# A change to a kernel

A Trainium2 kernel in raw Bass. Each change is traced through the code before it is run; then its result is given, and at the end why.

## The inputs

From the reference program:

~~~python
kernel_name = 'mk_dlrm_tower_d1_rec_r8_31a26a'
~~~

The reference program's inputs, by name, type and shape:

~~~text
r_dense: float32 [2048, 128]
ids: int32 [2048, 26]
tbl_0: float32 [12500, 128]
tbl_1: float32 [12500, 128]
tbl_2: float32 [1000, 128]
tbl_3: float32 [1250, 128]
tbl_4: float32 [12500, 128]
tbl_5: float32 [12500, 128]
tbl_6: float32 [1000, 128]
tbl_7: float32 [1000, 128]
tbl_8: float32 [1250, 128]
tbl_9: float32 [12500, 128]
tbl_10: float32 [1000, 128]
tbl_11: float32 [125000, 128]
tbl_12: float32 [12500, 128]
tbl_13: float32 [12500, 128]
tbl_14: float32 [1250, 128]
tbl_15: float32 [12500, 128]
tbl_16: float32 [1000, 128]
tbl_17: float32 [12500, 128]
tbl_18: float32 [1250, 128]
tbl_19: float32 [1000, 128]
tbl_20: float32 [1000, 128]
tbl_21: float32 [1000, 128]
tbl_22: float32 [1000, 128]
tbl_23: float32 [1000, 128]
tbl_24: float32 [1000, 128]
tbl_25: float32 [1000, 128]
W_top1: float32 [479, 512]
b_top1: float32 [512]
W_top2: float32 [512, 256]
b_top2: float32 [256]
W_top3: float32 [256, 1]
~~~

## The kernel

This version passes the check below. Parts that the changes do not touch are left out, as marked.

~~~python
from contextlib import ExitStack
import concourse.bass as bass
from concourse import mybir
F32 = mybir.dt.float32
F32R = mybir.dt.float32r
F16 = mybir.dt.float16
I32 = mybir.dt.int32
U32 = mybir.dt.uint32
ALU = mybir.AluOpType
ACT = mybir.ActivationFunctionType
# ... lines 11 to 17 stand in the diff
def plan(table_rows):
    nt = len(table_rows)
    least = min(table_rows)
    small = [f for f in range(nt) if table_rows[f] == least]
    first = ONEHOT - 7
    onehot = sorted(small[-7:] + small[:first])
    runs = []
    for n in range(nt + 1):
        if n - 1 in onehot:
            continue
# ... lines 28 to 32 left out
def pair_weight_pieces(nv, half, per_chunk):
    def triu(n, m):
        return n * nv - n * (n + 1) // 2 + m - n - 1
    pieces = []
    for m in range(nv - 1):
        pieces.append((triu(m, m + 1), min(half, nv - 1 - m), m // per_chunk, m % per_chunk * half, 1))
    for n in range(half):
        pieces.append((triu(n, nv - half + n), 1, (nv - 1) // per_chunk, (nv - 1) % per_chunk * half + n, 1))
        m = nv - half + n
        while m < nv - 1:
            cnt = min(nv - 1 - m, per_chunk - m % per_chunk)
# ... lines 44 to 46 left out
def dlrm_tower(nc, r_dense, ids, tables, W1, b1, W2, b2, W3, out):
    B, NT = ids.shape
    D = r_dense.shape[1]
    F1, F2 = W1.shape[1], W2.shape[1]
    NV = NT + 1
    HALF = (NV - 1) // 2
    PAIRS = NV * HALF
    TILES = B // P
    UNITS = TILES // 2
    END = UNITS - 1
    Q = 2 * P
    NJ, NI = 4, P // 4
    PER = NI // BLOCKS
    F1C, F2C = F1 // P, F2 // P
    PC = -(-PAIRS // P)
# ... lines 62 to 68 stand in the diff
    place = {n: i for i, n in enumerate(flat)}
    dense_round = [r for r in range(NR) if 0 in rounds[r]][0]
    V = tables[onehot[0]].shape[0]
    CH = 8
    VP = V // CH
    VP16 = VP // 16 * 16
    assert VP * CH == V and VP <= P and V <= 2048 and D == P and F1C == 4 and F2C == 2 and K % 2 == 0
    assert NV % 2 == 1 and MC * PC == NV and KP <= P and 2 * PER * NV <= 512 and dense_round == NR - 1
    w1_pieces = pair_weight_pieces(NV, HALF, MC)
    STORED = 16 * NJ
    SHUFFLED = 16 * (PC + 1)
    WEIGHTS = 16 * (len(w1_pieces) + 5)
    dots = nc.dram_tensor("dots", (2, NV, NV, Q), F32, kind="Internal").ap()
    dots_last = nc.dram_tensor("dots_last", (2, NV, NV, P), F32, kind="Internal").ap()
    ids_rows = nc.dram_tensor("ids_rows", (UNITS, K, Q), F16, kind="Internal").ap()
    with ExitStack() as ctx:
# ... lines 85 to 88 left out
        def sem(name):
            return ctx.enter_context(nc.semaphore(name))
        T = sb("T", [P, 3, P, NV], F32)
        tab_hi = sb("tab_hi", [P, K, CH, D], F32R)
        tab_lo = sb("tab_lo", [P, K, CH, D], F32R)
        hot = sb("hot", [P, 2, CH, Q], F32R)
        rows = sb("rows", [P, 2, len(flat), D], F32)
        gram = sb("gram", [P, 2, NV, Q // NJ], F32)
        pairs = sb("pairs", [P, 2, PC, Q], F32)
        dense = sb("dense", [P, 2, Q], F32)
        w1 = sb("w1", [P, PC + 1, F1], F32)
        w2 = sb("w2", [P, F1C, F2], F32)
        w3 = sb("w3", [P, F2C], F32)
        bias1 = sb("bias1", [P, F1C], F32)
        bias2 = sb("bias2", [P, F2C], F32)
        h1 = sb("h1", [P, F1C, Q], F32)
        h2 = sb("h2", [P, F2C, 2, P], F32)
        y = sb("y", [P, TILES], F32)
        ids_all = sb("ids_all", [P, TILES, NT], I32)
        ids_first = sb("ids_first", [P, NT], I32)
        ids_near = sb("ids_near", [P, 2, K, Q], F16)
# ... lines 110 to 121 stand in the diff
        ids_first_landed = sem("ids_first_landed")
        ids_landed = sem("ids_landed")
        dense_landed = [sem(f"dense_landed{l}") for l in range(2)]
# ... lines 125 to 131 stand in the diff
        dots_last_stored = [sem(f"dots_last_stored{l}") for l in range(2)]
        shuffled_last = [[sem(f"shuffled_last{l}_{c}") for c in range(PC)] for l in range(2)]
        stored = sem("stored")
        ident_zero = sem("ident_zero")
        ident_ready = sem("ident_ready")
        ident_half_ready = sem("ident_half_ready")
        minus_row_ready = sem("minus_row_ready")
        ids_hot_ready = sem("ids_hot_ready")
        ids_turned = sem("ids_turned")
        ids_t_ready = sem("ids_t_ready")
        ids_spread = sem("ids_spread")
        ids_relative = sem("ids_relative")
        top_ready = sem("top_ready")
        hi_ready = sem("hi_ready")
        lo_ready = sem("lo_ready")
        hot_ready = sem("hot_ready")
        hot_looked = sem("hot_looked")
        turned = sem("turned")
        look_free = sem("look_free")
        dense_ready = sem("dense_ready")
        gram_done = sem("gram_done")
        gram_free = sem("gram_free")
        l1_done = sem("l1_done")
        h1_ready = sem("h1_ready")
        l2_done = sem("l2_done")
        h2_ready = sem("h2_ready")
        l3_done = sem("l3_done")
        y_ready = sem("y_ready")
        ids_v = ids.rearrange("(p t) f -> p t f", p=P)
        dense_v = r_dense.rearrange("(p t) d -> p t d", p=P)
        def second(u):
            return 1 + u % 2
        def T_tile(u, l):
# ... lines 165 to 178 stand in the diff
            order += first_half(u) + second_half(u)
        order += [("turn", END, 1, r) for r in range(NR)]
        use_of = {key: i for i, key in enumerate(order)}
        assert NR == 5 and K == 10 and len(use_of) == len(order) == UNITS * (len(LOOKS) + 2 * NR)
        def bank_of(key):
            return use_of[key] % RING
        def spread_bank(j):
            return [mlp_ps[:, 1].rearrange("p f q -> p (f q)"), gram_ps[:, 0], gram_ps[:, 1],
                    mlp_ps[:, 0].rearrange("p f q -> p (f q)"), look_ps[:, 3]][j]
# ... lines 188 to 193 stand in the diff
            return [mlp_ps[:, 0, 0], mlp_ps[:, 1, 0], gram_ps[:, 0], gram_ps[:, 1]][f][:, 0:P]
        def last_l2(l, f):
            return look_ps[:, 2, f * P:(f + 1) * P] if l == 0 else look_ps[:, 2 + f, 0:P]
        def last_l3(l):
            return look_ps[:, l, 0:1]
        def dots_store(rows_dram, j, first, end):
            at = 64 * (j // 2) + NV * (j % 2)
            return (rows_dram.rearrange("m n (j i) -> m n j i", j=NJ)[:, :, j],
                    gram[at:at + NV, j % 2, :, first:end])
        def pairs_load(rows_dram, c, dst):
            samples, step = rows_dram.shape[2], NV + 1
            count = min(MC, NV - 1 - MC * c)
            src = rows_dram.rearrange("m n s -> (m n s)")[(MC * c * step + 1) * samples:
                                                          ((MC * c + count) * step + 1) * samples]
            src = src.rearrange("(m x) -> m x", m=count)[:, 0:HALF * samples]
            return dst[0:count * HALF], src.rearrange("m (k s) -> m k s", k=HALF)
        def far_load(rows_dram, dst):
            first, step = (NV - HALF) * NV, NV + 1
            return (dst[KP - HALF:KP],
                    rows_dram.rearrange("m n s -> (m n) s")[first:first + (HALF - 1) * step + 1:step])
        def last_pairs(l, c):
            return pairs[0:KP, END % 2, c, l * P:(l + 1) * P]
        block = ctx.enter_context(nc.Block())
# ... lines 217 to 227 stand in the diff
                    sp.wait_ge(turned, NR * (t - 1))
                sp.dma_start(rows[:, l, place[0], :], dense_v[:, t, :]).then_inc(dense_landed[l], 16)
            def load_ids_near(u):
                if u >= 2:
# ... lines 232 to 244 stand in the diff
                    sp.dma_start(bias2[:], b2.rearrange("(c p) -> p c", p=P)).then_inc(weights_landed, 16)
            def shuffle(u):
                if u >= 2:
                    sp.wait_ge(shuffled[u % 2], SHUFFLED * (u // 2))
                sp.wait_ge(gram_free, 2 * BLOCKS * (u + 1))
                for j in range(NJ):
                    sp.dma_start(*dots_store(dots[u % 2], j, 0, 2 * NI)).then_inc(dots_stored, 16)
                if u >= 2:
                    sp.wait_ge(l1_done, 2 * (u - 1))
                sp.wait_ge(dots_stored, STORED * (u + 1))
                for c in range(PC):
                    sp.dma_start(*pairs_load(dots[u % 2], c, pairs[0:KP, u % 2, c])).then_inc(shuffled[u % 2], 16)
                sp.dma_start(*far_load(dots[u % 2], pairs[0:KP, u % 2, PC - 1])).then_inc(shuffled[u % 2], 16)
            def shuffle_last(l, groups, chunks):
                sp.wait_ge(gram_free, BLOCKS * (2 * END + l + 1))
                for j in groups:
                    sp.dma_start(*dots_store(dots_last[l], j, l * NI, (l + 1) * NI)).then_inc(dots_last_stored[l], 16)
                if l == 0:
                    sp.wait_ge(l1_done, 2 * (END - 1))
                sp.wait_ge(dots_last_stored[l], STORED)
                for c in chunks:
                    sp.dma_start(*pairs_load(dots_last[l], c, last_pairs(l, c))).then_inc(shuffled_last[l][c], 16)
                if l == 0:
# ... lines 268 to 295 stand in the diff
            sp.dma_start(out.rearrange("(p t) o -> p (t o)", p=P), y[:]).then_inc(stored, 16)
            sp.wait_ge(stored, 16)
        @block.gpsimd
        def _(pool):
# ... lines 300 to 303 left out
            nc.gpsimd.iota(minus_row[:], pattern=[[0, 1]], base=0, channel_multiplier=-CH,
                           allow_small_or_imprecise_dtypes=True).then_inc(minus_row_ready, 1)
            def gather(t):
                if t == 0:
                    pool.wait_ge(ids_first_landed, 16)
                if t == 1:
                    pool.wait_ge(ids_landed, 16)
                index = ids_first if t == 0 else ids_all[:, t]
# ... lines 312 to 317 stand in the diff
                        pool.indirect_dma_start(
                            rows[:, t % 2, place[n], :], None, tables[n - 1],
                            bass.IndirectOffsetOnAxis(ap=index[:, n - 1:n].bitcast(U32), axis=0),
                        ).then_inc(rows_landed[t % 2][r], 16)
            for t in range(TILES):
                gather(t)
# ... lines 324 to 344 stand in the diff
                if u >= 2:
                    dve.wait_ge(l1_done, 2 * (u - 1))
                dve.wait_ge(look_free, use_of["turn", u, l, dense_round] + 1)
                if u == END:
                    dst = dense[:, u % 2, l * P:(l + 1) * P].rearrange("p (g s i) -> p g s i", g=2, s=2)
                else:
                    dst = dense[:, u % 2].rearrange("p (g s l i) -> p l g s i", g=2, s=2, l=2)[:, l]
                nc.vector.tensor_copy(dst, T_tile(u, l)[:, :, 0].rearrange("p (g i s) -> p g s i", g=2, s=2)
# ... lines 353 to 359 stand in the diff
                    dve.wait_ge(gram_done, BLOCKS * (2 * u + l) + b + 1)
                    first = l * NI + b * PER
                    nc.vector.tensor_copy(gram[:, :, :, first:first + PER],
                                          gram_ps[:, b % 2, 0:2 * PER * NV].rearrange("p (i s n) -> p s n i", s=2, n=NV)
                                          ).then_inc(gram_free, 1)
            nc.vector.memset(ids_hot[:, K * TILES:], 0.0).then_inc(ids_hot_ready, 1)
            dve.wait_ge(ident_ready, 1)
            nc.vector.tensor_copy(ident_half, ident[0:K, 0:K].rearrange("p (k o) -> p k o", o=1).to_broadcast([K, K, P])
                                  ).then_inc(ident_half_ready, 1)
            dve.wait_ge(ids_landed, 16)
            ids_hot_v = ids_hot[:, 0:K * TILES].rearrange("p (t k) -> p t k", k=K)
# ... lines 371 to 393 stand in the diff
            gram_out(END, 0)
            dense_out(END, 1)
            gram_out(END, 1)
# ... lines 397 to 404 stand in the diff
                    "p (k q) -> p k q", k=2), ACT.Identity, bias=minus_row[:VP]).then_inc(ids_relative, 2)
            def make_relative(u):
                act.wait_ge(ids_near_landed[u % 2], 16 * ((u + 1) // 2))
                nc.scalar.activation(ids_near[:VP, u % 2], ids_near[:VP, u % 2], ACT.Identity,
                                     bias=minus_row[:VP]).then_inc(ids_relative, K)
# ... lines 410 to 417 stand in the diff
                    nc.scalar.copy(T_unit(u)[:, :, :, n0], src[:, 0:Q].rearrange("p (l q) -> p l q", l=2)
                                   ).then_inc(look_free, 1)
                else:
                    n1 = onehot[ks[1]] + 1
                    nc.scalar.copy(T_unit(u)[:, :, :, n0:n1 + 1:n1 - n0].rearrange("p l q n -> p n l q"),
                                   src.rearrange("p (n l q) -> p n l q", n=2, l=2)).then_inc(look_free, 1)
            def turn_out(u, l, r):
                n, cnt = rounds[r][0], len(rounds[r])
                act.wait_ge(turned, NR * (2 * u + l) + r + 1)
                if r == dense_round and u > 0:
                    act.wait_ge(dense_ready, 2 * u - 1 + l)
                nc.scalar.copy(T_tile(u, l)[:, :, n:n + cnt].rearrange("p q n -> p n q"),
                               look_ps[:, bank_of(("turn", u, l, r)), 0:cnt * P].rearrange("p (n q) -> p n q", n=cnt)
                               ).then_inc(look_free, 1)
            def h1_out(u, half):
                if u == 0 and half == 0:
                    act.wait_ge(weights_landed, WEIGHTS)
# ... lines 435 to 442 stand in the diff
                if u > 0:
                    act.wait_ge(l3_done, u)
                for f in range(F2C):
                    for g in range(2):
                        relu = nc.scalar.activation(h2[:, f, :, g * 64:(g + 1) * 64].rearrange("p l (i s) -> p s l i", s=2),
                                                    mlp_ps[:, 0, f, g * P:(g + 1) * P].rearrange(
                                                        "p (s l i) -> p s l i", s=2, l=2),
                                                    ACT.Relu, bias=bias2[:, f:f + 1])
                    relu.then_inc(h2_ready, 1)
            def y_out(u):
                act.wait_ge(l3_done, u + 1)
                nc.scalar.copy(y[:, 2 * u:2 * u + 2], mlp_ps[:, 1, 0, 0:2]).then_inc(y_ready, 1)
            def last_h1_out(l):
                for step in range(F1C if l else F1C // 2):
                    act.wait_ge(l1_done, 2 * END + 2 * l + step + 1)
                    for f in ([step] if l else [2 * step, 2 * step + 1]):
                        nc.scalar.activation(h1[:, f, l * P:(l + 1) * P], last_l1(l, f), ACT.Relu,
                                             bias=bias1[:, f:f + 1]).then_inc(h1_ready, 1)
            def last_h2_out(l):
                for f in range(F2C):
                    act.wait_ge(l2_done, UNITS + (f + 1 if l else 0))
                    nc.scalar.activation(h2[:, f, l].rearrange("p (g i s) -> p g s i", g=2, s=2),
                                         last_l2(l, f).rearrange("p (g s i) -> p g s i", g=2, s=2),
                                         ACT.Relu, bias=bias2[:, f:f + 1]).then_inc(h2_ready, 1)
            def last_y_out(l):
                act.wait_ge(l3_done, UNITS + l)
                nc.scalar.copy(y[:, TILES - 2 + l:TILES - 1 + l], last_l3(l)).then_inc(y_ready, 1)
            def last_store(groups):
                act.wait_ge(gram_free, BLOCKS * TILES)
                for j in groups:
                    act.dma_start(*dots_store(dots_last[1], j, NI, 2 * NI)).then_inc(dots_last_stored[1], 16)
            def last_load(chunks):
                act.wait_ge(dots_last_stored[1], STORED)
                for c in chunks:
                    act.dma_start(*pairs_load(dots_last[1], c, last_pairs(1, c))).then_inc(shuffled_last[1][c], 16)
                act.dma_start(*far_load(dots_last[1], last_pairs(1, PC - 1))).then_inc(shuffled_last[1][PC - 1], 16)
# ... lines 479 to 514 stand in the diff
                turn_out(u, 1, 0)
                turn_out(u, 1, 1)
                if u > 1:
                    h2_out(u - 2)
                look_out(u + 1, 0)
                if u + 2 < UNITS:
# ... lines 521 to 531 stand in the diff
                turn_out(u + 1, 0, 1)
# ... lines 533 to 538 stand in the diff
                turn_out(u + 1, 0, 4)
                look_out(u + 1, 5)
# ... lines 541 to 556 stand in the diff
            last_h1_out(1)
            last_h2_out(1)
            last_y_out(1)
        @block.tensor
        def _(pe):
            def take_bank(key):
                if use_of[key] >= RING:
                    pe.wait_ge(look_free, use_of[key] - RING + 1)
# ... lines 565 to 578 stand in the diff
                if r == dense_round:
                    pe.wait_ge(dense_landed[l], 16 * (u + 1))
                pe.wait_ge(rows_landed[l][r], 16 * (len(rounds[r]) - (r == dense_round)) * (u + 1))
                bank = take_bank(("turn", u, l, r))
                for i, n in enumerate(rounds[r]):
                    mm = pe.transpose(look_ps[:, bank, i * P:(i + 1) * P], rows[:, l, place[n], :], ident[:])
                mm.then_inc(turned, 1)
            def products(u, l, b):
                t = 2 * u + l
# ... lines 588 to 594 stand in the diff
                for i in range(b * PER, (b + 1) * PER):
                    for g in range(2):
                        at = (i - b * PER) * 2 * NV
                        mm = pe.matmul(gram_ps[64 * g:64 * g + 2 * NV, b % 2, at:at + 2 * NV], src[:, g, i],
                                       src[:, g, i], start=True, stop=True)
# ... lines 600 to 615 stand in the diff
                                   start=(c == 0), stop=(c == PC))
                    if c == PC and f % 2 == 1:
                        mm.then_inc(l1_done, 1)
            def layer2(u, first, end):
                for i in range(first, end):
                    f, c = i // F1C, i % F1C
                    if i == 0:
                        pe.wait_ge(h1_ready, F1C * (u + 1))
                    mm = pe.matmul(mlp_ps[:, 0, f], w2[:, c, f * P:(f + 1) * P], h1[:, c],
                                   start=(c == 0), stop=(c == F1C - 1))
                    if i == F2C * F1C - 1:
# ... lines 627 to 632 stand in the diff
                                       start=(c == 0), stop=(c == F2C - 1))
                mm.then_inc(l3_done, 1)
            def last_layer1(l):
                def product(f, c, first):
                    if c == PC:
                        rhs, kk = dense[:, END % 2, l * P:(l + 1) * P], P
                    else:
                        pe.wait_ge(shuffled_last[l][c], 32 if c == PC - 1 else 16)
                        rhs, kk = pairs[:KP, END % 2, c, l * P:(l + 1) * P], KP
                    return pe.matmul(last_l1(l, f), w1[:kk, c, f * P:(f + 1) * P], rhs,
                                     start=(c == first), stop=(c == PC - 1))
                pe.wait_ge(dense_ready, 2 * END + l + 1)
                if l == 0:
                    for f in range(F1C):
                        for c in (PC, *range(PC)):
                            mm = product(f, c, PC)
                        if f % 2 == 1:
                            mm.then_inc(l1_done, 1)
                    return
                for f in range(F1C):
                    product(f, PC, PC)
                for c in range(PC):
                    for f in range(F1C):
                        mm = product(f, c, PC)
                        if c == PC - 1:
                            mm.then_inc(l1_done, 1)
            def last_layer2(l):
                for f in range(F2C):
                    for c in range(F1C):
                        if f == 0:
                            pe.wait_ge(h1_ready, F1C * (END + l) + c + 1)
                        mm = pe.matmul(last_l2(l, f), w2[:, c, f * P:(f + 1) * P], h1[:, c, l * P:(l + 1) * P],
                                       start=(c == 0), stop=(c == F1C - 1))
                    if l == 1 or f == F2C - 1:
                        mm.then_inc(l2_done, 1)
            def last_layer3(l):
                for c in range(F2C):
                    pe.wait_ge(h2_ready, F2C * (END + l) + c + 1)
                    mm = pe.matmul(last_l3(l), h2[:, c, l], w3[:, c:c + 1], start=(c == 0), stop=(c == F2C - 1))
                mm.then_inc(l3_done, 1)
            def turn_ids(t, dst):
                return pe.transpose(dst, ids_hot[:, t * K:t * K + P], ident[:])
            pe.wait_ge(ident_ready, 1)
            pe.wait_ge(ids_hot_ready, 4)
            for t in range(2):
                mm = turn_ids(t, mlp_ps[:, 0, 0, t * P:(t + 1) * P])
            mm.then_inc(ids_turned, 1)
            pe.wait_ge(ident_half_ready, 1)
            pe.wait_ge(ids_t_ready, 1)
            for k in range(K):
                mm = pe.matmul(spread_bank(k // 2)[:, k % 2 * Q:(k % 2 + 1) * Q], ident_half[:, k], ids_t[:, 0:Q],
# ... lines 684 to 704 stand in the diff
            for u in range(END):
                if u > 1:
                    layer2(u - 2, 0, 3)
# ... lines 708 to 710 left out
                turn(u, 1, 0)
# ... lines 712 to 715 left out
                turn(u, 1, 1)
                products(u, 0, 3)
                look(u + 1, 0)
# ... lines 719 to 739 left out
                if u > 0:
                    layer1(u - 1, 14, 16)
                look(u + 1, 3)
                turn(u + 1, 0, 2)
                turn(u + 1, 0, 3)
                look(u + 1, 4)
                turn(u + 1, 0, 4)
                look(u + 1, 5)
# ... lines 748 to 750 left out
            turn(END, 1, 0)
            products(END, 0, 1)
            layer2(END - 2, 5, 8)
# ... lines 754 to 766 stand in the diff
            products(END, 1, 1)
            layer2(END - 1, 4, 6)
# ... lines 769 to 776 stand in the diff
            pe.wait_ge(gram_free, BLOCKS * TILES)
            last_layer1(1)
            last_layer2(1)
# ... lines 780 to 796 left out
~~~

## The check

Each version is built for the chip and then run in the instruction-level simulator with its race detector on. The run must end, and the outputs must be finite and agree with the reference within bounds. A version can fail by a data race, a semaphore race, a deadlock, NaN or inf, wrong values, a read of memory that it has not written, or a refusal by the build. The simulator fills memory that was never written with NaN and refuses most reads of bytes that still belong to an earlier tile.

## Change 1, to the kernel above

~~~diff
--- before.py
+++ after.py
@@ -11,7 +11,6 @@
 P = 128
 ONEHOT = 10
 RING = 4
-RAWS = 4
 MAX_ROUND = 4
 LOW_BITS = 12
 BLOCKS = 4
@@ -62,7 +61,10 @@
     MC = NV // PC
     KP = MC * HALF
     K = ONEHOT
-    LOOKS = ((0, 1), (2, 3), (4, 5), (6, 7), (8,), (9,))
+    LOOKS_FIRST = ((1, 0), (3, 2), (5, 4), (6, 7), (8,), (9,))
+    LOOKS = ((0, 2), (4, 6), (7, 8), (9, 1), (3,), (5,))
+    WHOLE = (1, 3, 5)
+    IDS_PLACE = 7
     onehot, rounds = plan([t.shape[0] for t in tables])
     NR = len(rounds)
     flat = [n for r in rounds for n in r]
@@ -110,12 +112,19 @@
         ident = sb("ident", [P, P], F32)
         minus_row = sb("minus_row", [P, 1], F32)
         spare = T[:, 2].rearrange("p q n -> p (q n)")
-        raw = [spare[:, i * CH * D:(i + 1) * CH * D] for i in range(3)] + [h1[:].rearrange("p f q -> p (f q)")]
-        top = [gram[:].rearrange("p s n q -> p (s n q)")[:VP, i * CH * D:(i + 1) * CH * D] for i in range(2)]
-        ids_hot = T[:, 1].rearrange("p q n -> p (q n)")[:, 0:K * (TILES - 1) + P]
-        ident_half = T[:, 1].rearrange("p q n -> p (q n)")[0:K, P * K:2 * P * K].bitcast(F16)[:, 0:P * K].rearrange(
-            "p (k o) -> p k o", k=K)
-        ids_t = pairs[:].rearrange("p a c q -> p (a c q)").bitcast(F16)[0:K, 0:B]
+        ids_hot = spare[:, 2 * CH * D:2 * CH * D + K * (TILES - 1) + P]
+        ident_half = spare[0:K, 5 * CH * D // 2:5 * CH * D // 2 + P * K // 2].bitcast(F16).rearrange("p (k o) -> p k o", k=K)
+        ids_t = rows[:, 1, IDS_PLACE:].rearrange("p n d -> p (n d)").bitcast(F16)[0:K, 0:B]
+        def table_at(region, first):
+            return region[:, first:first + CH * D].rearrange("p (c d) -> p c d", c=CH)
+        gram_flat = gram[:].rearrange("p s n q -> p (s n q)")
+        raw_slots = [table_at(spare, 0), table_at(spare, CH * D), table_at(gram_flat, 2 * CH * D)]
+        whole_raw = [table_at(w1[:].rearrange("p c f -> p (c f)"), 0), table_at(pairs[:].rearrange("p a c q -> p (a c q)"), 0),
+                     table_at(h1[:].rearrange("p f q -> p (f q)"), 0)]
+        in_turn = [k for k in range(K) if k not in WHOLE]
+        raw = [whole_raw[WHOLE.index(k)] if k in WHOLE else raw_slots[in_turn.index(k) % 3] for k in range(K)]
+        top = [table_at(gram_flat, 0), table_at(gram_flat, CH * D),
+               table_at(w2[:].rearrange("p c f -> p (c f)"), 0)]
         look_ps = psum("look_ps", [P, RING, 512], F32)
         gram_ps = psum("gram_ps", [P, 2, 512], F32)
         mlp_ps = psum("mlp_ps", [P, 2, 2, Q], F32)
@@ -125,7 +134,7 @@
         rows_landed = [[sem(f"rows_landed{l}_{r}") for r in range(NR)] for l in range(2)]
         ids_rows_stored = sem("ids_rows_stored")
         ids_near_landed = [sem(f"ids_near_landed{i}") for i in range(2)]
-        raw_landed = [sem(f"raw_landed{i}") for i in range(RAWS)]
+        raw_landed = [sem(f"raw_landed{k}") for k in range(K)]
         weights_landed = sem("weights_landed")
         dots_stored = sem("dots_stored")
         shuffled = [sem(f"shuffled{i}") for i in range(2)]
@@ -165,14 +174,22 @@
             return T[:, l * second(u)]
         def T_unit(u):
             return T[:, 0:second(u) + 1:second(u)]
+        def looks(u):
+            return LOOKS if u else LOOKS_FIRST
+        looked_first = [k for g in LOOKS_FIRST for k in g]
+        looked = [k for g in LOOKS for k in g]
+        def look_count(u, k):
+            return K * u + (looked if u else looked_first).index(k) + 1
+        def split_count(k):
+            return looked.index(k) + 1
         def first_half(u):
             return [("turn", u, 1, 0), ("turn", u, 1, 1), ("look", u + 1, 0), ("turn", u, 1, 2), ("look", u + 1, 1),
                     ("turn", u, 1, 3), ("turn", u, 1, 4), ("look", u + 1, 2)]
         def second_half(u):
             return [("turn", u + 1, 0, 0), ("turn", u + 1, 0, 1), ("look", u + 1, 3), ("turn", u + 1, 0, 2),
                     ("turn", u + 1, 0, 3), ("look", u + 1, 4), ("turn", u + 1, 0, 4), ("look", u + 1, 5)]
-        START = [("look", 0, 0), ("look", 0, 1), ("look", 0, 2), ("turn", 0, 0, 0), ("turn", 0, 0, 1),
-                 ("look", 0, 3), ("turn", 0, 0, 2), ("turn", 0, 0, 3), ("look", 0, 4), ("turn", 0, 0, 4),
+        START = [("look", 0, 0), ("look", 0, 1), ("turn", 0, 0, 0), ("look", 0, 2), ("turn", 0, 0, 1),
+                 ("look", 0, 3), ("turn", 0, 0, 2), ("look", 0, 4), ("turn", 0, 0, 3), ("turn", 0, 0, 4),
                  ("look", 0, 5)]
         order = list(START)
         for u in range(END):
@@ -188,6 +205,8 @@
         def ids_bank(g):
             return [mlp_ps[:, 1].rearrange("p f q -> p (f q)"), gram_ps[:, 0], gram_ps[:, 1],
                     mlp_ps[:, 0].rearrange("p f q -> p (f q)")][g]
+        def l1_order(u):
+            return (2, 3, 0, 1) if u == END - 1 else (0, 1, 2, 3)
         def last_l1(l, f):
             if l == 0:
                 return look_ps[:, f // 2, f % 2 * P:(f % 2 + 1) * P]
@@ -217,11 +236,11 @@
         @block.sync
         def _(sp):
             def load_raw(k):
-                if k >= RAWS:
-                    sp.wait_ge(lo_ready, k - RAWS + 1)
-                src = tables[onehot[k]].rearrange("(p c) d -> p (c d)", c=CH)
-                sp.dma_start(raw[k % RAWS][0:VP16], src[0:VP16]).then_inc(raw_landed[k % RAWS], 16)
-                sp.dma_start(raw[k % RAWS][VP16:VP], src[VP16:VP]).then_inc(raw_landed[k % RAWS], 16)
+                if k not in WHOLE and in_turn.index(k) >= 3:
+                    sp.wait_ge(lo_ready, in_turn.index(k) - 2)
+                src = tables[onehot[k]].rearrange("(p c) d -> p c d", c=CH)
+                sp.dma_start(raw[k][0:VP16], src[0:VP16]).then_inc(raw_landed[k], 16)
+                sp.dma_start(raw[k][VP16:VP], src[VP16:VP]).then_inc(raw_landed[k], 16)
             def load_dense(u, l):
                 t = 2 * u + l
                 if u > 0:
@@ -232,13 +251,13 @@
                     sp.wait_ge(hot_ready, K * (u - 1))
                 sp.dma_start(ids_near[:, u % 2], ids_rows[u:u + 1].rearrange("u k q -> u (k q)")
                              .to_broadcast([P, K * Q])).then_inc(ids_near_landed[u % 2], 16)
-            def load_pair_weights(first, end):
-                for w_row, cnt, c, r, step in w1_pieces[first:end]:
-                    sp.dma_start(w1[r:r + step * (cnt - 1) + 1:step, c, :], W1[w_row:w_row + cnt, :]
-                                 ).then_inc(weights_landed, 16)
-            def load_other_weights():
+            def load_pair_weights(c):
+                for w_row, cnt, chunk, r, step in w1_pieces:
+                    if chunk == c:
+                        sp.dma_start(w1[r:r + step * (cnt - 1) + 1:step, c, :], W1[w_row:w_row + cnt, :]
+                                     ).then_inc(weights_landed, 16)
+            def load_small_weights():
                 sp.dma_start(w1[:, PC, :], W1[PAIRS:PAIRS + D, :]).then_inc(weights_landed, 16)
-                sp.dma_start(w2[:], W2.rearrange("(c p) f -> p c f", p=P)).then_inc(weights_landed, 16)
                 with nc.allow_non_contiguous_dma(reason="a few hundred words"):
                     sp.dma_start(w3[:], W3.rearrange("(c p) o -> p (c o)", p=P)).then_inc(weights_landed, 16)
                     sp.dma_start(bias1[:], b1.rearrange("(c p) -> p c", p=P)).then_inc(weights_landed, 16)
@@ -268,28 +287,36 @@
                     sp.dma_start(*far_load(dots_last[l], last_pairs(l, PC - 1))).then_inc(shuffled_last[l][PC - 1], 16)
             sp.dma_start(ids_first[:], ids_v[:, 0, :]).then_inc(ids_first_landed, 16)
             sp.dma_start(ids_all[:], ids_v).then_inc(ids_landed, 16)
-            for k in range(RAWS):
+            for k in range(6):
                 load_raw(k)
             load_dense(0, 0)
-            load_raw(RAWS)
+            load_raw(6)
+            load_small_weights()
+            load_raw(7)
             sp.wait_ge(ids_t_ready, UNITS)
             sp.dma_start(ids_rows.rearrange("u k q -> k u q"), ids_t.rearrange("k (u q) -> k u q", u=UNITS)
                          ).then_inc(ids_rows_stored, 16)
-            load_raw(RAWS + 1)
+            load_raw(8)
+            load_raw(9)
             sp.wait_ge(ids_rows_stored, 16)
             load_ids_near(1)
-            pieces = -(-len(w1_pieces) // (K - RAWS - 2))
-            for k in range(RAWS + 2, K):
-                load_raw(k)
-                load_pair_weights(pieces * (k - RAWS - 2), pieces * (k - RAWS - 1))
             load_dense(0, 1)
-            load_other_weights()
+            load_pair_weights(2)
             for u in range(END):
                 load_dense(u + 1, 0)
                 if u + 2 < UNITS:
                     load_ids_near(u + 2)
                 load_dense(u + 1, 1)
+                if u == 0:
+                    sp.wait_ge(lo_ready, split_count(WHOLE[0]))
+                    load_pair_weights(0)
+                    sp.wait_ge(lo_ready, split_count(WHOLE[1]))
                 shuffle(u)
+                if u == 0:
+                    load_pair_weights(1)
+                    sp.wait_ge(hi_ready, K)
+                    sp.wait_ge(lo_ready, K)
+                    sp.dma_start(w2[:], W2.rearrange("(c p) f -> p c f", p=P)).then_inc(weights_landed, 16)
             shuffle_last(0, range(NJ), range(PC))
             shuffle_last(1, range(NJ // 2), range(0, PC, 2))
             sp.wait_ge(y_ready, UNITS + 1)
@@ -312,6 +339,8 @@
                 for r in range(NR):
                     if t >= 2:
                         pool.wait_ge(turned, NR * (t - 2) + r + 1)
+                    if t == 1 and r == 2:
+                        pool.wait_ge(ids_rows_stored, 16)
                     for n in rounds[r]:
                         if n == 0:
                             continue
@@ -324,21 +353,29 @@
         @block.vector
         def _(dve):
             def split(k):
-                dve.wait_ge(raw_landed[k % RAWS], 32 * (k // RAWS + 1))
-                if k >= 2:
-                    dve.wait_ge(hi_ready, k - 1)
-                nc.vector.tensor_scalar(top[k % 2].bitcast(I32), raw[k % RAWS][:VP].bitcast(I32), -(1 << LOW_BITS),
+                i = split_count(k) - 1
+                lead = top[2 if k in WHOLE else i % 2]
+                dve.wait_ge(raw_landed[k], 32)
+                if k in WHOLE:
+                    dve.wait_ge(hot_looked, look_count(0, k))
+                    dve.wait_ge(hi_ready, i)
+                    dve.wait_ge(lo_ready, i)
+                elif i >= 2:
+                    dve.wait_ge(hi_ready, i - 1)
+                nc.vector.tensor_scalar(lead[:VP].bitcast(I32), raw[k][:VP].bitcast(I32), -(1 << LOW_BITS),
                                         None, ALU.bitwise_and).then_inc(top_ready, 1)
-                dve.wait_ge(top_ready, k + 1)
-                nc.vector.tensor_tensor(tab_lo[:VP, k].rearrange("p c d -> p (c d)"), raw[k % RAWS][:VP], top[k % 2],
-                                        ALU.subtract).then_inc(lo_ready, 1)
-            def compare(u, k):
-                g = K * u + k
-                dve.wait_ge(ids_relative, g + 1)
-                if g >= 2:
-                    dve.wait_ge(hot_looked, g - 1)
+                dve.wait_ge(top_ready, i + 1)
+                nc.vector.tensor_tensor(tab_lo[:VP, k], raw[k][:VP], lead[:VP], ALU.subtract).then_inc(lo_ready, 1)
+            def compare(u, at):
+                k = (looked if u else looked_first)[at]
+                if u == 0:
+                    dve.wait_ge(ids_relative, k // 2 * 2 + 2)
+                else:
+                    dve.wait_ge(ids_relative, K * (u + 1))
+                if K * u + at >= 2:
+                    dve.wait_ge(hot_looked, K * u + at - 1)
                 for c in range(CH):
-                    eq = nc.vector.tensor_scalar(hot[:VP, k % 2, c], ids_near[:VP, u % 2, k], float(c), None,
+                    eq = nc.vector.tensor_scalar(hot[:VP, at % 2, c], ids_near[:VP, u % 2, k], float(c), None,
                                                  ALU.is_equal)
                 eq.then_inc(hot_ready, 1)
             def dense_out(u, l):
@@ -353,7 +390,7 @@
                                       ).then_inc(dense_ready, 1)
             def gram_out(u, l):
                 if u == 0 and l == 0:
-                    dve.wait_ge(hi_ready, K)
+                    dve.wait_ge(hi_ready, len(in_turn))
                 if u > 0 and l == 0:
                     dve.wait_ge(dots_stored, STORED * u)
                 for b in range(BLOCKS):
@@ -371,23 +408,29 @@
             nc.vector.tensor_copy(ids_hot_v[:, :, 0:1], ids_all[:, :, onehot[0]:onehot[0] + 1]).then_inc(ids_hot_ready, 1)
             nc.vector.tensor_copy(ids_hot_v[:, :, 1:3], ids_all[:, :, onehot[1]:onehot[2] + 1]).then_inc(ids_hot_ready, 1)
             nc.vector.tensor_copy(ids_hot_v[:, :, 3:], ids_all[:, :, onehot[3]:onehot[-1] + 1]).then_inc(ids_hot_ready, 1)
-            split(0)
-            split(1)
-            for k in range(K):
-                compare(0, k)
-                if k + 2 < K:
-                    split(k + 2)
+            for at in range(K):
+                if looked_first[at] not in WHOLE:
+                    split(looked_first[at])
+                compare(0, at)
             compare(1, 0)
             dense_out(0, 0)
             for u in range(END):
                 gram_out(u, 0)
-                for k in range(1, 6):
-                    compare(u + 1, k)
+                for at in range(1, 5):
+                    compare(u + 1, at)
+                if u == 0:
+                    split(WHOLE[0])
+                compare(u + 1, 5)
                 dense_out(u, 1)
+                if u == 0:
+                    split(WHOLE[1])
                 compare(u + 1, 6)
                 gram_out(u, 1)
-                for k in range(7, K):
-                    compare(u + 1, k)
+                compare(u + 1, 7)
+                if u == 0:
+                    split(WHOLE[2])
+                compare(u + 1, 8)
+                compare(u + 1, 9)
                 if u + 2 < UNITS:
                     compare(u + 2, 0)
                 dense_out(u + 1, 0)
@@ -397,8 +440,9 @@
         @block.scalar
         def _(act):
             def hi_out(k):
-                act.wait_ge(top_ready, k + 1)
-                nc.scalar.copy(tab_hi[:VP, k].rearrange("p c d -> p (c d)"), top[k % 2]).then_inc(hi_ready, 1)
+                i = split_count(k) - 1
+                act.wait_ge(top_ready, i + 1)
+                nc.scalar.copy(tab_hi[:VP, k], top[2 if k in WHOLE else i % 2][:VP]).then_inc(hi_ready, 1)
             def spread_out(j):
                 act.wait_ge(ids_spread, j + 1)
                 nc.scalar.activation(ids_near[:VP, 0, 2 * j:2 * j + 2], spread_bank(j)[:VP].rearrange(
@@ -410,8 +454,8 @@
             def look_out(u, g):
                 if g == 0 and u > 0:
                     act.wait_ge(gram_done, BLOCKS * (2 * u - 1))
-                ks = LOOKS[g]
-                act.wait_ge(hot_looked, K * u + ks[-1] + 1)
+                ks = sorted(looks(u)[g])
+                act.wait_ge(hot_looked, max(look_count(u, k) for k in ks))
                 n0 = onehot[ks[0]] + 1
                 src = look_ps[:, bank_of(("look", u, g))]
                 if len(ks) == 1:
@@ -435,8 +479,8 @@
                 act.wait_ge(l1_done, 2 * u + half + 1)
                 if u > 0 and half == 0:
                     act.wait_ge(l2_done, u)
-                for f in range(half * F1C // 2, (half + 1) * F1C // 2):
-                    nc.scalar.activation(h1[:, f], mlp_ps[:, half, f % 2], ACT.Relu, bias=bias1[:, f:f + 1]
+                for f in l1_order(u)[half * F1C // 2:(half + 1) * F1C // 2]:
+                    nc.scalar.activation(h1[:, f], mlp_ps[:, f // 2, f % 2], ACT.Relu, bias=bias1[:, f:f + 1]
                                          ).then_inc(h1_ready, 1)
             def h2_out(u):
                 act.wait_ge(l2_done, u + 1)
@@ -479,36 +523,30 @@
             act.wait_ge(ids_turned, 1)
             nc.scalar.copy(ids_t[:, 0:Q], mlp_ps[0:K, 0, 0]).then_inc(ids_t_ready, 1)
             act.wait_ge(minus_row_ready, 1)
-            spread_out(0)
+            for j in range(K // 2):
+                spread_out(j)
             hi_out(0)
-            spread_out(1)
-            spread_out(2)
-            spread_out(3)
-            hi_out(1)
-            spread_out(4)
+            look_out(0, 0)
+            hi_out(2)
             for g in range(4):
                 cnt = min(2, UNITS - 1 - 2 * g)
                 act.wait_ge(ids_turned, g + 2)
                 nc.scalar.copy(ids_t[:, (2 * g + 1) * Q:(2 * g + 1 + cnt) * Q], ids_bank(g)[0:K, 0:cnt * Q]
                                ).then_inc(ids_t_ready, cnt)
-            hi_out(2)
-            hi_out(3)
-            look_out(0, 0)
+            look_out(0, 1)
+            turn_out(0, 0, 0)
             hi_out(4)
-            hi_out(5)
-            look_out(0, 1)
             hi_out(6)
+            look_out(0, 2)
+            turn_out(0, 0, 1)
             hi_out(7)
-            look_out(0, 2)
-            turn_out(0, 0, 0)
-            turn_out(0, 0, 1)
             hi_out(8)
-            hi_out(9)
             look_out(0, 3)
             turn_out(0, 0, 2)
-            turn_out(0, 0, 3)
+            hi_out(9)
             make_relative(1)
             look_out(0, 4)
+            turn_out(0, 0, 3)
             turn_out(0, 0, 4)
             look_out(0, 5)
             for u in range(END):
@@ -521,11 +559,15 @@
                     make_relative(u + 2)
                 turn_out(u, 1, 2)
                 look_out(u + 1, 1)
+                if u == 0:
+                    hi_out(WHOLE[0])
                 turn_out(u, 1, 3)
                 turn_out(u, 1, 4)
                 if u > 1:
                     y_out(u - 2)
                 look_out(u + 1, 2)
+                if u == 0:
+                    hi_out(WHOLE[1])
                 turn_out(u + 1, 0, 0)
                 if u > 0:
                     h1_out(u - 1, 0)
@@ -533,6 +575,8 @@
                 if u > 0:
                     h1_out(u - 1, 1)
                 look_out(u + 1, 3)
+                if u == 0:
+                    hi_out(WHOLE[2])
                 turn_out(u + 1, 0, 2)
                 turn_out(u + 1, 0, 3)
                 look_out(u + 1, 4)
@@ -541,16 +585,16 @@
             turn_out(END, 1, 0)
             turn_out(END, 1, 1)
             h2_out(END - 2)
-            y_out(END - 2)
+            h1_out(END - 1, 0)
             turn_out(END, 1, 2)
-            h1_out(END - 1, 0)
             turn_out(END, 1, 3)
             h1_out(END - 1, 1)
             turn_out(END, 1, 4)
+            y_out(END - 2)
             h2_out(END - 1)
-            y_out(END - 1)
             last_store(range(NJ // 2, NJ))
             last_h1_out(0)
+            y_out(END - 1)
             last_load(range(1, PC, 2))
             last_h2_out(0)
             last_y_out(0)
@@ -565,14 +609,23 @@
                 return bank_of(key)
             def look(u, g):
                 bank = take_bank(("look", u, g))
-                for at, k in enumerate(LOOKS[g]):
-                    pe.wait_ge(hot_ready, K * u + k + 1)
-                    if u == 0:
-                        pe.wait_ge(hi_ready, k + 1)
-                        pe.wait_ge(lo_ready, k + 1)
+                for k in looks(u)[g]:
+                    at, slot = sorted(looks(u)[g]).index(k), (look_count(u, k) - 1) % 2
+                    dst = look_ps[:, bank, at * Q:(at + 1) * Q]
+                    pe.wait_ge(hot_ready, look_count(u, k))
+                    if u == 0 and k in WHOLE:
+                        pe.wait_ge(raw_landed[k], 32)
+                        for c in range(CH):
+                            mm = pe.matmul(dst, raw[k][:VP, c], hot[:VP, slot, c].bitcast(F32),
+                                           start=(c == 0), stop=(c == CH - 1))
+                        mm.then_inc(hot_looked, 1)
+                        continue
+                    if u <= 1:
+                        pe.wait_ge(hi_ready, split_count(k))
+                        pe.wait_ge(lo_ready, split_count(k))
                     for c in range(CH):
                         for half, w in enumerate((tab_hi, tab_lo)):
-                            mm = pe.matmul(look_ps[:, bank, at * Q:(at + 1) * Q], w[:VP, k, c], hot[:VP, k % 2, c],
+                            mm = pe.matmul(dst, w[:VP, k, c], hot[:VP, slot, c],
                                            start=(c == 0 and half == 0), stop=(c == CH - 1 and half == 1))
                     mm.then_inc(hot_looked, 1)
             def turn(u, l, r):
@@ -588,7 +641,7 @@
                 if b == 0:
                     pe.wait_ge(look_free, use_of["turn", u, l, NR - 1] + 1)
                     if l == 0:
-                        pe.wait_ge(look_free, use_of["look", u, len(LOOKS) - 1] + 1)
+                        pe.wait_ge(look_free, use_of["look", u, len(looks(u)) - 1] + 1)
                 if BLOCKS * t + b >= 2:
                     pe.wait_ge(gram_free, BLOCKS * t + b - 1)
                 src = T_tile(u, l).rearrange("p (g i s) n -> p g i (s n)", g=2, s=2)
@@ -600,16 +653,16 @@
                 mm.then_inc(gram_done, 1)
             def layer1(u, first, end):
                 for i in range(first, end):
-                    f, c = i // (PC + 1), i % (PC + 1)
+                    f, c = l1_order(u)[i // (PC + 1)], i % (PC + 1)
                     if i == 0:
                         if u == 0:
                             pe.wait_ge(weights_landed, WEIGHTS)
                         pe.wait_ge(shuffled[u % 2], SHUFFLED * (u // 2 + 1))
                         pe.wait_ge(dense_ready, 2 * u + 2)
-                        if u > 0:
-                            pe.wait_ge(h2_ready, F2C * u)
-                    if i == F1C * (PC + 1) // 2 and u > 0:
-                        pe.wait_ge(y_ready, u)
+                    if u > 0 and c == 0 and f == 0:
+                        pe.wait_ge(h2_ready, F2C * u)
+                    if u > 0 and c == 0 and f == 2:
+                        pe.wait_ge(y_ready, u if u < END - 1 else u - 1)
                     kk = P if c == PC else KP
                     rhs = dense[:, u % 2] if c == PC else pairs[:kk, u % 2, c]
                     mm = pe.matmul(mlp_ps[:, f * 2 // F1C, f % 2], w1[:kk, c, f * P:(f + 1) * P], rhs,
@@ -627,6 +680,8 @@
                         mm.then_inc(l2_done, 1)
             def layer3(u):
                 pe.wait_ge(h2_ready, F2C * (u + 1))
+                if u == END - 2:
+                    pe.wait_ge(h1_ready, F1C * (u + 1) + F1C // 2)
                 for l in range(2):
                     for c in range(F2C):
                         mm = pe.matmul(mlp_ps[:, 1, 0, l:l + 1], h2[:, c, l], w3[:, c:c + 1],
@@ -684,21 +739,21 @@
                                start=True, stop=True)
                 if k % 2 == 1:
                     mm.then_inc(ids_spread, 1)
+            look(0, 0)
             pe.wait_ge(ids_relative, K)
             for t in range(2, TILES):
                 g, at = (t // 2 - 1) // 2, (t - 2) % 4
                 mm = turn_ids(t, ids_bank(g)[:, at * P:(at + 1) * P])
                 if at == 3 or t == TILES - 1:
                     mm.then_inc(ids_turned, 1)
-            look(0, 0)
             look(0, 1)
+            turn(0, 0, 0)
             look(0, 2)
-            turn(0, 0, 0)
             turn(0, 0, 1)
             look(0, 3)
             turn(0, 0, 2)
+            look(0, 4)
             turn(0, 0, 3)
-            look(0, 4)
             turn(0, 0, 4)
             look(0, 5)
             pe.wait_ge(ids_t_ready, UNITS)
@@ -754,13 +809,13 @@
             products(END, 0, 2)
             turn(END, 1, 1)
             products(END, 0, 3)
-            layer1(END - 1, 0, 4)
-            layer3(END - 2)
+            layer1(END - 1, 0, 8)
             turn(END, 1, 2)
-            layer1(END - 1, 4, 12)
+            layer1(END - 1, 8, 12)
             turn(END, 1, 3)
             layer1(END - 1, 12, 16)
             turn(END, 1, 4)
+            layer3(END - 2)
             layer2(END - 1, 0, 3)
             products(END, 1, 0)
             layer2(END - 1, 3, 4)
@@ -769,8 +824,8 @@
             products(END, 1, 2)
             layer2(END - 1, 6, 8)
             products(END, 1, 3)
+            last_layer1(0)
             layer3(END - 1)
-            last_layer1(0)
             last_layer2(0)
             last_layer3(0)
             pe.wait_ge(y_ready, UNITS)
~~~

### Trace

1. Hunks in order.
- `RAWS` goes. `LOOKS_FIRST`, `LOOKS`, `WHOLE = (1, 3, 5)` and `IDS_PLACE = 7` arrive.
- `ids_hot` and `ident_half` move from `T[:, 1]` to `spare` (`T[:, 2]`); `ids_t` moves from `pairs` to `rows[:, 1, 7:]`. Raw tables 1, 3, 5 sit in `w1`, `pairs`, `h1`; the others take three slots; a third `top` sits in `w2`.
- `raw_landed` becomes one semaphore per table. `looks`, `look_count`, `split_count` and a new `START` appear.
- `l1_order` swaps halves for unit END-1.
- SP: raw loads, weight loads and their waits move. Pool gains a wait on `ids_rows_stored`.
- DVE: `split` and `compare` are reordered. ACT: `hi_out`, `look_out`, `h1_out` and the tail move. PE: whole fp32 looks, `layer1`, `layer3` and tail order change.

2. Sizes. The 16 layer-1 products are `F1C * (PC + 1)`, so PC = 3. The printed shapes fit NV = 27, HALF = 13, MC = 9, KP = 117. The four `ids_turned` groups fit UNITS = 8, TILES = 16, B = 2048, END = 7. `spare` holds 128*27 = 3456 words: raw slots 0..2047, `ids_hot` 2048..2325 (10*15+128), `ident_half` 2560..3199. `gram` holds 2*27*64 = 3456: tops 0..2047, slot 2 at 2048..3071. `w1` chunks 0 and 1, `h1` and `w2` give exactly 1024 words each; `pairs` has 1536. Nothing overlaps or runs out, and no buffer grows.

3. Is `spare` overwritten early? Its first later writer is `look_out(1, 0)`, through `T_unit(1)` = T slots 0 and 2. It waits `hot_looked` 12, hence all of `look(0, *)`, which waited `lo_ready` 7, and the PE transposes and spreads before that. Unit 0 uses slots 0 and 1, now unaliased.

4. `ids_t` spans 2048 halves, 1024 words, places 7..14 of 17. `gather(1)` waits `ids_rows_stored` at `r == 2`; `load_dense(0, 1)` comes after the SP wait on it. Rounds 0 and 1 must hold at most 7 places together. The lines of `plan` that decide this are left out. Five rounds of at most 4 covering 17 allow 3+4 first, and also 4+4; no printed line shows a collision. The spread matmul reads before the store through `ids_spread`, `ids_relative`, `ids_turned`, `ids_t_ready`.

5. Split numbering. `looked` = 0,2,4,6,7,8,9,1,3,5. DVE skips WHOLE in the first pass and so splits 0,2,4,6,7,8,9; ACT's `hi_out` runs in that order, then 1,3,5. So `hi_ready`, `lo_ready` and `top_ready` match `split_count`. For i = 2 the wait `hi_ready >= 1` frees top 0 of ACT's copy; for i = 6, `>= 5` does so again. Slot reuse: k = 6 waits `lo_ready` 1, k = 9 waits 4, each the prior tenant's count.

6. Hot slots. PE walks `looks(u)[g]` in written order, 1,0,3,2,5,4,6,7,8,9, equal to `looked_first`. The slot is `(look_count - 1) % 2`, equal to `at % 2` as K is even. Reuse waits `hot_looked >= K*u + at - 1`, the count of at-2. PSUM halves follow the sorted index on both PE and ACT. Two groups in a bank run one after another, so the second start clears only the bits of a finished group.

7. Could the start deadlock? PE `look(0,0)` needs `hot_ready` 2, `raw_landed[1]`, `hi_ready` 1. DVE compares k=1, splits 0, compares k=0; ACT does the five spreads, then `hi_out(0)`. It closes. `hi_out(6)` before `look_out(0,2)` needs `split(6)`, after `compare` at=5, which needs `hot_looked` 4 (`look(0,1)`). `hi_out(8)` needs `raw_landed[8]`, behind SP's `ids_t_ready` 8; ACT makes those copies before `look_out(0,1)`. `hi_out(9)` needs `split(9)` after compare at=8, `hot_looked` 7, met by `look(0,3)`. `make_relative(1)` follows `load_ids_near(1)`. PE and ACT orders both match `START`, and spread bank 3 is first reused by `look(0,2)`, after `ids_relative >= K`.

8. Unit 0 of the loop. DVE `split(1)` comes after compare(1,4), which needs `hot_looked` 13. ACT `hi_out(1)` follows `look_out(1,1)`, count 14; both come from `look(1,1)`. `split(3)` waits `hi_ready` 8 and follows `dense_out(0,1)`, whose `turn_out(0,1,4)` follows `hi_out(1)`. ACT `look_out(1,2)` needs compare(1,5), which precedes `dense_out(0,1)`. `split(5)` waits `hi_ready` 9, before `turn_out(1,0,0)` on ACT; `look_out(1,3)` needs compares 6 and 7, both earlier. `look(1,3)`, `(1,4)`, `(1,5)` wait counts 8, 9, 10. No cycle appears on the printed lines.

9. Are borrowed weights overwritten while read? `split(1)` waits `hot_looked` 1, so PE is done with `w1`; SP writes chunk 0 after `lo_ready` 8 and chunk 1 later. Chunks 2 and 3 are outside raw 1. `pairs` waits `lo_ready` 9 before `shuffle(0)`, and raw 3's split waited its look. `w2` waits both counts 10. `h1` is first written by `h1_out(0,0)` after `weights_landed` WEIGHTS, which includes that `w2` load. The DMA count is pieces over chunks 0,1,2 plus 4 small plus `w2`, matching +5. `gram_out(0,0)` waits `hi_ready` 7 and `gram_done`, after every needed split.

10. Operand legality: `raw[k][:VP, c]` is fp32 and `hot...bitcast(F32)` fp32, 128 by 256 into half a bank. Hot was written by DVE as 0 or 1, so the product is exact selection. The AND runs on I32 views into fp32 scratch, as both sides are bitcast.

11. Tail. `layer1(6, 0, 8)` does f = 2, 3 in `mlp_ps[:, 1]`, waiting `y_ready >= 5` for `y_out(4)`; that bank's last reader, `h1_out(5, 1)`, is covered by the `h1_ready` 24 that `layer2(5)` waited. f = 0 waits `h2_ready` 12, so `h2_out(5)` has drained bank 0. `h1_out(6,0)` takes f = 2, 3 at `l1_done` 13 and waits `l2_done` 6 before overwriting `h1`. `layer3(5)` now follows and writes bank 1: its `h1_ready` 4*6+2 = 26 shows both halves of that bank read.

12. Does `layer3(6)` overwrite what `y_out(5)` reads? The old y wait on layer1 is now one less. `layer3(6)` waits `h2_ready` 14 from `h2_out(6)`, issued on ACT after `y_out(5)`. The Trainium skill states the ScalarE queue is strict FIFO; the kernel already signals both g halves of `h2_out` by the second one's increment. That closes it. `h2_out(6)` waits `l3_done` 6, met by `layer3(5)`.

13. `last_layer1(0)` now precedes `layer3(6)`, so the `h2_ready` wait no longer guards look banks 0 and 1. `products(END,1,0)` has already waited `look_free` past `("turn", END, 1, 4)`, so these banks are drained. `last_h1_out(0)` waits `l1_done` 15, after all of `layer2(6)` on PE, so overwriting `h1` is ordered. `y_out(6)` at `l3_done` 7 follows; `last_y_out(0)` makes `y_ready` 8 for PE's wait. `last_h2_out(0)` waits `l2_done` 8, after `layer3(6)` read `h2`.

14. No fault follows from the printed lines. The riskiest new accesses are `ids_t` inside `rows`, closed by `if t == 1 and r == 2` if the first two rounds fill at most 7 places, and the borrowed `w1`, closed by `sp.wait_ge(lo_ready, split_count(WHOLE[0]))`. The version is expected to run through with values in bounds.

Verdict before the run: it passes the check (chance of passing: 84 in 100).

### Result

The version passed the check. It also gave the right result on a Trainium2 chip.

## Why change 1 passed

A near version failed with a data race:

~~~text
RaceCondition: Single-core race (core 0)
WRITE(w2) without proper synchronization with prior op READ(w2) which is DVE instruction #179, but this WRITE is only synchronized with DVE instructions through #178. The current op is SDMA packets on HWDGE queue of SP (qSPDynamicHW) engines 0,1,2,3,4,5,6,7,8,9,10,11,12,13,14,15 (#96 on engine 0).
Prior Instruction I-1397 : DVE TensorTensor wait:S[top_ready]>=10 out=[dt.float32r@tab_lo_set+5120:[[10240, 125], [1, 1024]]] in=[dt.float32@h1_set:[[1024, 125], [1, 1024]], dt.float32@w2_set:[[1024, 125], [1, 1024]]] op=AluOpType.subtract  update:S[lo_ready]++1
[cut]
~~~

From that version to this one:

~~~diff
--- before.py
+++ after.py
@@ -316,4 +316,5 @@
                     load_pair_weights(1)
                     sp.wait_ge(hi_ready, K)
+                    sp.wait_ge(lo_ready, K)
                     sp.dma_start(w2[:], W2.rearrange("(c p) f -> p c f", p=P)).then_inc(weights_landed, 16)
             shuffle_last(0, range(NJ), range(PC))
~~~

The borrowing that the near version got wrong is `w2`. Its bytes serve as `top[2]`, the lead of tables 1, 3 and 5, until the layer-2 weights are loaded into them. Each lead has two readers: ACT's copy in `hi_out`, counted by `hi_ready`, and DVE's subtract in `split`, counted by `lo_ready`. Neither count implies the other. The load is safe because SP waits `sp.wait_ge(hi_ready, K)` and also `sp.wait_ge(lo_ready, K)`.

The near version lacked only the second wait. Its message names DVE #179, a TensorTensor subtract that waits `top_ready>=10` and reads `h1_set` and `w2_set`: the subtract of `split(WHOLE[2])`, table 5, the tenth split. Through `hi_ready` 10 SP knows ACT copied the lead, and ACT had waited for `top_ready` 10. That covers DVE only through #178, in the code the masking operation that made the lead. The subtract after it was unordered with the DMA write (#96).

The rule, from message and code, is that an overwrite must be ordered after every reader. Here `lo_ready` 10 is raised by that subtract itself. The same wait protects `h1`: `h1_out(0, 0)` waits `WEIGHTS`, which includes this load.

The trace in hindsight. The forecast was right. Step 9 decided it: "`w2` waits both counts 10" names both readers' counts, and the near run shows the second is needed. Step 14 instead ranked `ids_t` in `rows` and `w1` as riskiest, without naming `w2`.

The recount agrees: `split_count` of 1, 3 and 5 is 8, 9 and 10, `WEIGHTS` has four small loads plus `w2`, and `layer3(5)` waits `h1_ready` 26.

Step 4 rested on left-out lines of `plan`. The simulator pass settles that rounds 0 and 1 raise no race there with `ids_t`. Step 2's eight units follow from the printed shape of `ids`, [2048, 26]: B = 2048, `TILES = B // P` and `UNITS = TILES // 2`. The chip's right result is a separate observation.

To carry over. When a buffer is lent as scratch to two engines and then reloaded by DMA, check that the load is ordered after the last read of each reader, by a wait on its final count or on a count raised after a wait that covers that read; one reader's count may cover the other engine only up to the instruction that produced the data.
